# A change to a kernel

A Trainium2 kernel in Tile for eight cores. Each change is traced through the code before it is run; then its result is given, and at the end why.

## The inputs

From the reference program:

~~~python
kernel_name = 'mk_flamingo_gated_d1_seqx_r2_70709e'
~~~

The reference program's inputs, by name, type and shape, before any split over the cores:

~~~text
x: bfloat16 [2, 1024, 2048]
ctx_4096: bfloat16 [2, 2048, 2048]
g_xattn: bfloat16 [1]
g_ffn: bfloat16 [1]
L0_xattn_x1_scale: bfloat16 [1]
L0_xattn_x1_zp: bfloat16 [1]
L0_xattn_x2_scale: bfloat16 [1]
L0_xattn_x2_zp: bfloat16 [1]
L0_ffn_A: bfloat16 [4, 16, 2048]
L0_ffn_B: bfloat16 [4, 2048, 16]
L0_ffn_Wr: bfloat16 [4, 2048]
~~~

## The kernel

This version passes the check below.

~~~python
import concourse.bass as bass
import concourse.tile as tile
from concourse import mybir
from concourse.libnrt import ArmIdentity, get_dma_mask_from_physical
from concourse.masks import make_identity
BF = mybir.dt.bfloat16
F32 = mybir.dt.float32
U16 = mybir.dt.uint16
ALU = mybir.AluOpType
ACTF = mybir.ActivationFunctionType
ENG = mybir.EngineType
AX = mybir.AxisListType
NARM = 128
PA = {a.logical: a.pa for a in (ArmIdentity(k, n=NARM) for k in range(NARM))}
def mask_to(src, dst):
    return get_dma_mask_from_physical(PA[src].phys, PA[dst].phys)
def input_shard_spec():
    return {
        "x": ("core_a", None, None),
        "ctx_4096": ("core_a", None, ("core_b", "hbm")),
        "L0_ffn_B": (None, ("core_b", "hbm"), None),
    }
def kernel(tc, ins, outs):
    nc = tc.nc
    x, ctx = ins["x"], ins["ctx_4096"]
    A, Bm, Wr = ins["L0_ffn_A"], ins["L0_ffn_B"], ins["L0_ffn_Wr"]
    out = outs[0]
    D = 2048
    NT = 8
    NS = 512
    KT = 16
    groups = [list(range(8))]
    import contextlib
    with contextlib.ExitStack() as st:
        cp = st.enter_context(tc.sbuf_pool(name="const", bufs=1))
        big = st.enter_context(tc.sbuf_pool(name="big", bufs=1))
        xp = st.enter_context(tc.sbuf_pool(name="xp", bufs=2))
        qp = st.enter_context(tc.sbuf_pool(name="qp", bufs=2))
        wk = st.enter_context(tc.sbuf_pool(name="wk", bufs=2))
        sm = st.enter_context(tc.sbuf_pool(name="sm", bufs=3))
        ps_a = st.enter_context(tc.psum_pool(name="psa", bufs=2))
        ps_t = st.enter_context(tc.psum_pool(name="pst", bufs=3))
        ps_s = st.enter_context(tc.psum_pool(name="pss", bufs=1))
        pid = nc.sync.partition_id()
        j = pid % 4
        ident = cp.tile([128, 128], BF, name="ident")
        make_identity(nc, ident[:])
        sc = cp.tile([1, 8], BF, name="sc")
        nc.vector.memset(sc[:], 0.0)
        for i, k in enumerate(["L0_xattn_x1_scale", "L0_xattn_x1_zp", "L0_xattn_x2_scale", "L0_xattn_x2_zp", "g_xattn", "g_ffn"]):
            nc.scalar.dma_start(sc[0:1, i:i + 1], ins[k][:].unsqueeze(0))
        ones = cp.tile([1, 128], BF, name="ones")
        nc.vector.memset(ones[:], 1.0)
        scp = ps_s.tile([128, 512], F32, name="small")
        nc.tensor.matmul(scp[:, 0:8], ones[:], sc[:], start=True, stop=True)
        scb = cp.tile([128, 8], F32, name="scb")
        nc.vector.tensor_copy(scb[:], scp[:, 0:8])
        s1, z1, s2, z2 = (scb[:, i:i + 1] for i in range(4))
        inv = cp.tile([128, 2], F32, name="inv")
        nc.vector.reciprocal(inv[:, 0:1], s1)
        nc.vector.reciprocal(inv[:, 1:2], s2)
        th = cp.tile([128, 2], F32, name="th")
        nc.scalar.activation(th[:], scb[:, 4:6], ACTF.Tanh)
        kx = cp.tile([128, 1], F32, name="kx")
        nc.vector.tensor_scalar(kx[:], th[:, 0:1], s1, s2, ALU.mult, ALU.mult)
        kf = cp.tile([128, 1], F32, name="kf")
        nc.vector.tensor_scalar(kf[:], th[:, 1:2], 4.0, None, ALU.mult)
        eps = cp.tile([128, 1], F32, name="eps")
        nc.vector.memset(eps[:], 1e-5)
        q2 = big.tile([128, KT, NS], BF, name="q2")
        ctxv = ctx[0].rearrange("(kt p) n -> p kt n", p=128)
        for c in range(4):
            cc = xp.tile([128, 4, NS], BF, name="cc")
            nc.sync.dma_start(cc[:], ctxv[:, c * 4:(c + 1) * 4, :])
            cu = xp.tile([128, 4, NS], U16, name="cu")
            nc.vector.tensor_scalar(cu[:], cc[:], inv[:, 1:2], z2, ALU.mult, ALU.add)
            nc.vector.tensor_scalar(q2[:, c * 4:(c + 1) * 4, :], cu[:], 255.0, z2, ALU.min, ALU.subtract)
        xr = big.tile([128, NT, NS], BF, name="xr")
        nc.sync.dma_start(xr[:], x[0].rearrange("(t p) c -> p t c", p=128)[:, :, bass.ds(j * NS, NS)])
        wn = big.tile([68, D], BF, name="wn")
        nc.scalar.dma_start(wn[0:64, :], A.rearrange("e r i -> (e r) i"))
        nc.scalar.dma_start(wn[64:68, :], Wr[:, :])
        ws = big.tile([68, NS], BF, name="ws")
        nc.sync.dma_start(ws[0:64, :], A.rearrange("e r i -> (e r) i")[:, bass.ds(j * NS, NS)])
        nc.sync.dma_start(ws[64:68, :], Wr[:, bass.ds(j * NS, NS)])
        wt = cp.tile([128, 4, 68], BF, name="wt")
        for i in range(4):
            tp = ps_t.tile([128, 8, 128], BF, name="tp")
            nc.tensor.transpose(tp[:, 0, 0:68], ws[:, i * 128:(i + 1) * 128], ident[0:68, 0:68])
            nc.vector.tensor_copy(wt[:, i, :], tp[:, 0, 0:68])
        wnf = big.tile([68, 128], F32, name="wnf")
        csum = cp.tile([68, 1], F32, name="csum")
        nc.vector.reduce_sum(csum[:], wn[:], axis=AX.X)
        nc.vector.memset(wnf[:], 1.0)
        nc.vector.tensor_scalar(wnf[:], wnf[:], csum[:], None, ALU.mult)
        idf = cp.tile([128, 128], F32, name="idf")
        nc.vector.tensor_copy(idf[:], ident[:])
        csp = ps_s.tile([128, 512], F32, name="small")
        nc.tensor.matmul(csp[:, 0:68], wnf[:], idf[0:68, 0:68], start=True, stop=True)
        cs = cp.tile([128, 68], F32, name="cs")
        nc.scalar.copy(cs[:], csp[:, 0:68])
        bn = big.tile([128, 4, 4, 16], BF, name="bn")
        for e in range(4):
            nc.scalar.dma_start(bn[:, e, :, :], Bm[e].rearrange("(p o) r -> p o r", p=128))
        bt = cp.tile([64, NS], BF, name="bt")
        bnr = big.tile([128, 4, 4, 16], BF, name="bnr")
        nc.vector.tensor_copy(bnr[:].rearrange("p o e r -> p e o r"), bn[:])
        for o in range(4):
            tp = ps_t.tile([128, 8, 128], BF, name="tp")
            nc.tensor.transpose(tp[0:64, 0, :], bnr[:, o, :, :].rearrange("p e r -> p (e r)"), ident[:])
            nc.vector.tensor_copy(bt[:].rearrange("k (p o) -> k p o", o=4)[:, :, o], tp[0:64, 0, :])
        pay = [cp.tile([128, 70], F32, name=f"pay{t}") for t in range(NT)]
        rcv = [cp.tile([128, 3, 70], F32, name=f"rcv{t}") for t in range(NT)]
        gath = [big.tile([128, 8, NS], BF, name=f"gath{t}") for t in range(NT)]
        with tc.collective(replica_groups=groups, sems=2 * NT,
                           shared_outs=[r[:] for r in rcv] + [g[:] for g in gath]) as cc_:
            def send_stats(t):
                for arm in tc.SwitchCoreId([ENG.Pool], n=NARM):
                    me = arm.logical
                    grp = me - me % 4
                    for d in range(1, 4):
                        to = grp + (me % 4 + d) % 4
                        cc_.remote_dma(rcv[t][:, d - 1, :], pay[t][:], remote_sem=cc_.sems[t],
                                       pid=PA[to].pnc, routing_id=PA[to].rid, dma_engine_mask=mask_to(me, to))
                cc_.wait_inc(cc_.sems[t], 48, acquire=[rcv[t][:]])
            def send_out(t, ot):
                for arm in tc.SwitchCoreId([ENG.Pool, ENG.SP], n=NARM):
                    me = arm.logical
                    root = me - me % 8
                    cc_.remote_dma(gath[t][:, me % 8, :], ot[:], remote_sem=cc_.sems[NT + t],
                                   pid=PA[root].pnc, routing_id=PA[root].rid, dma_engine_mask=mask_to(me, root))
                    if me == root:
                        total = sum(bin(mask_to(root + r, root)).count("1") for r in range(8))
                        cc_.wait_inc(cc_.sems[NT + t], total, acquire=[gath[t][:]])
                        for b in range(2):
                            nc.sync.dma_start(out[b, t * 128:(t + 1) * 128, :], gath[t][:, b * 4:(b + 1) * 4, :].rearrange("p r c -> p (r c)"))
            for t in range(NT):
                xt = xp.tile([128, D], BF, name="xt")
                nc.sync.dma_start(xt[:], x[0, t * 128:(t + 1) * 128, :])
                stt = sm.tile([128, 4, 6], F32, name="stt")
                for i in range(4):
                    nc.vector.bn_stats(stt[:, i, :], xt[:, i * 512:(i + 1) * 512])
                mv = sm.tile([128, 2], F32, name="mv")
                nc.vector.bn_aggr(mv[:], stt[:].rearrange("p a b -> p (a b)"))
                sd = sm.tile([128, 1], F32, name="sd")
                nc.scalar.activation(sd[:], mv[:, 1:2], ACTF.Sqrt, bias=eps[:])
                rs = sm.tile([128, 1], F32, name="rs")
                nc.vector.reciprocal(rs[:], sd[:])
                qa = sm.tile([128, 1], F32, name="qa")
                nc.vector.tensor_scalar(qa[:], rs[:], inv[:, 0:1], None, ALU.mult)
                qb = sm.tile([128, 1], F32, name="qb")
                nc.vector.tensor_tensor(qb[:], mv[:, 0:1], qa[:], ALU.mult)
                nc.vector.tensor_tensor(qb[:], z1, qb[:], ALU.subtract)
                xu = xp.tile([128, D], U16, name="xu")
                nc.vector.tensor_scalar(xu[:], xt[:], qa[:], qb[:], ALU.mult, ALU.add)
                xq = xp.tile([128, D], BF, name="xq")
                nc.vector.tensor_scalar(xq[:], xu[:], 255.0, z1, ALU.min, ALU.subtract)
                q1 = qp.tile([128, KT, 128], BF, name="q1")
                for h in range(2):
                    tp = ps_t.tile([128, 8, 128], BF, name="tp")
                    for i in range(8):
                        nc.tensor.transpose(tp[:, i, :], xq[:, (h * 8 + i) * 128:(h * 8 + i + 1) * 128], ident[:])
                    nc.scalar.copy(q1[:, h * 8:(h + 1) * 8, :], tp[:])
                at = ps_a.tile([128, NS], F32, name="at")
                for k in range(KT):
                    nc.tensor.matmul(at[:], q1[:, k, :], q2[:, k, :], start=(k == 0), stop=(k == KT - 1))
                x2 = wk.tile([128, NS], F32, name="x2")
                nc.vector.scalar_tensor_tensor(x2[:], at[:], kx[:], xr[:, t, :], ALU.mult, ALU.add)
                x2b = wk.tile([128, NS], BF, name="x2b")
                nc.scalar.activation(x2b[:], x2[:], ACTF.Copy, accum_out=pay[t][:, 68:69])
                sqj = wk.tile([128, NS], BF, name="sqj")
                nc.scalar.activation(sqj[:], x2[:], ACTF.Square, accum_out=pay[t][:, 69:70])
                tp = ps_t.tile([128, 8, 128], BF, name="tp")
                for i in range(4):
                    nc.tensor.transpose(tp[:, i, :], x2b[:, i * 128:(i + 1) * 128], ident[:])
                x2t = wk.tile([128, 4, 128], BF, name="x2t")
                nc.scalar.copy(x2t[:], tp[:, 0:4, :])
                mp = ps_s.tile([128, 512], F32, name="small")
                for i in range(4):
                    nc.tensor.matmul(mp[:, 0:68], x2t[:, i, :], wt[:, i, :], start=(i == 0), stop=(i == 3))
                nc.scalar.copy(pay[t][:, 0:68], mp[:, 0:68])
                send_stats(t)
                tot = sm.tile([128, 70], F32, name="tot")
                nc.vector.reduce_sum(tot[:], rcv[t][:].rearrange("p s c -> p c s"), axis=AX.X)
                nc.vector.tensor_tensor(tot[:], tot[:], pay[t][:], ALU.add)
                mq = sm.tile([128, 2], F32, name="mq")
                nc.vector.tensor_scalar(mq[:], tot[:, 68:70], 1.0 / D, None, ALU.mult)
                nm = sm.tile([128, 2], F32, name="nm")
                nc.vector.tensor_scalar(nm[:, 0:1], mq[:, 0:1], -1.0, None, ALU.mult)
                nc.vector.scalar_tensor_tensor(nm[:, 1:2], mq[:, 0:1], nm[:, 0:1], mq[:, 1:2], ALU.mult, ALU.add)
                nc.scalar.activation(nm[:, 1:2], nm[:, 1:2], ACTF.Sqrt, bias=eps[:])
                r2 = sm.tile([128, 1], F32, name="r2")
                nc.vector.reciprocal(r2[:], nm[:, 1:2])
                y = sm.tile([128, 68], F32, name="y")
                nc.vector.scalar_tensor_tensor(y[:], cs[:], nm[:, 0:1], tot[:, 0:68], ALU.mult, ALU.add)
                l8 = sm.tile([128, 8], F32, name="l8")
                nc.vector.memset(l8[:, 4:8], -3.0e38)
                nc.vector.tensor_scalar(l8[:, 0:4], y[:, 64:68], r2[:], None, ALU.mult)
                m8 = sm.tile([128, 8], F32, name="m8")
                nc.vector.max(m8[:], l8[:])
                nm1 = sm.tile([128, 1], F32, name="nm1")
                nc.vector.tensor_scalar(nm1[:], m8[:, 0:1], -1.0, None, ALU.mult)
                ex = sm.tile([128, 4], F32, name="ex")
                nc.scalar.activation(ex[:], l8[:, 0:4], ACTF.Exp, bias=nm1[:])
                ge = sm.tile([128, 4], F32, name="ge")
                sg = sm.tile([128, 1], F32, name="sg")
                nc.vector.scalar_tensor_tensor(ge[:], l8[:, 0:4], m8[:, 1:2], ex[:], ALU.is_ge, ALU.mult, accum_out=sg[:])
                rg = sm.tile([128, 1], F32, name="rg")
                nc.vector.reciprocal(rg[:], sg[:])
                nc.vector.tensor_scalar(rg[:], rg[:], r2[:], kf[:], ALU.mult, ALU.mult)
                nc.vector.tensor_scalar(ge[:], ge[:], rg[:], None, ALU.mult)
                gm = sm.tile([128, 4, 16], BF, name="gm")
                nc.vector.tensor_tensor(gm[:], y[:, 0:64].rearrange("p (e r) -> p e r", e=4), ge[:].unsqueeze(2).to_broadcast([128, 4, 16]), ALU.mult)
                tp2 = ps_t.tile([128, 8, 128], BF, name="tp")
                nc.tensor.transpose(tp2[0:64, 0, :], gm[:].rearrange("p e r -> p (e r)"), ident[:])
                gt = sm.tile([64, 128], BF, name="gt")
                nc.scalar.copy(gt[:], tp2[0:64, 0, :])
                dl = ps_a.tile([128, NS], F32, name="dl")
                nc.tensor.matmul(dl[:], gt[:], bt[:], start=True, stop=True)
                ot = wk.tile([128, NS], BF, name="ot")
                nc.vector.tensor_tensor(ot[:], dl[:], x2[:], ALU.add)
                send_out(t, ot)
~~~

## The check

Each version is built for the chip and then run in the instruction-level simulator with its race detector on. The run must end, and the outputs must be finite and agree with the reference within bounds. A version can fail by a data race, a semaphore race, a deadlock, NaN or inf, wrong values, a read of memory that it has not written, or a refusal by the build. The simulator fills memory that was never written with NaN and refuses most reads of bytes that still belong to an earlier tile. Tile gives a tile its slot at its first write; tiles of one tag take their slots in the order in which the code first writes them, while other ready work may be reordered; a deadlock over slots is found when the kernel is built. The race detector takes semaphore waits and drains, with what follows from them, as order. Queue order serves between TensorE's matmuls and transposes, except in the row-tile case below; on another engine it does not order a compute instruction's write after an earlier compute instruction's read, whatever the distance. It also counts as data races, when nothing orders them, two engines on one PSUM bank and 32-partition quadrant, reads included; two matmuls from different row tiles of one tiling mode into one bank and quadrant; and two Pool instructions in which different Q7 cores both read or both write the same 16 partitions, the cores being counted from each operand's start partition. A wait on an engine's compute instruction covers its earlier compute instructions. Most reads of SBUF or PSUM bytes last written under another tensor's name are refused, padding included.

## Change 1, to the kernel above

~~~diff
--- before.py
+++ after.py
@@ -1,3 +1,4 @@
+import contextlib
 import concourse.bass as bass
 import concourse.tile as tile
 from concourse import mybir
@@ -12,6 +13,10 @@
 AX = mybir.AxisListType
 NARM = 128
 PA = {a.logical: a.pa for a in (ArmIdentity(k, n=NARM) for k in range(NARM))}
+D = 2048
+NT = 8
+NS = 512
+SSQ, MID, NEGM, POSM, LOG, PW = 0, 1, 65, 66, 67, 71
 def mask_to(src, dst):
     return get_dma_mask_from_physical(PA[src].phys, PA[dst].phys)
 def input_shard_spec():
@@ -25,198 +30,317 @@
     x, ctx = ins["x"], ins["ctx_4096"]
     A, Bm, Wr = ins["L0_ffn_A"], ins["L0_ffn_B"], ins["L0_ffn_Wr"]
     out = outs[0]
-    D = 2048
-    NT = 8
-    NS = 512
-    KT = 16
     groups = [list(range(8))]
-    import contextlib
     with contextlib.ExitStack() as st:
         cp = st.enter_context(tc.sbuf_pool(name="const", bufs=1))
-        big = st.enter_context(tc.sbuf_pool(name="big", bufs=1))
-        xp = st.enter_context(tc.sbuf_pool(name="xp", bufs=2))
-        qp = st.enter_context(tc.sbuf_pool(name="qp", bufs=2))
-        wk = st.enter_context(tc.sbuf_pool(name="wk", bufs=2))
-        sm = st.enter_context(tc.sbuf_pool(name="sm", bufs=3))
+        w2 = st.enter_context(tc.sbuf_pool(name="w2", bufs=2))
+        w3 = st.enter_context(tc.sbuf_pool(name="w3", bufs=3))
         ps_a = st.enter_context(tc.psum_pool(name="psa", bufs=2))
-        ps_t = st.enter_context(tc.psum_pool(name="pst", bufs=3))
-        ps_s = st.enter_context(tc.psum_pool(name="pss", bufs=1))
-        pid = nc.sync.partition_id()
-        j = pid % 4
-        ident = cp.tile([128, 128], BF, name="ident")
+        ps_d = st.enter_context(tc.psum_pool(name="psd", bufs=1))
+        ps_q = st.enter_context(tc.psum_pool(name="psq", bufs=1))
+        ps_t = st.enter_context(tc.psum_pool(name="pst", bufs=2))
+        ps_s = st.enter_context(tc.psum_pool(name="pss", bufs=2))
+        def T(name, shape, dt=F32):
+            return cp.tile(shape, dt, name=name)
+        sc = T("sc", [1, 8], BF)
+        nc.vector.memset(sc[:], 0.0)
+        for i, k in enumerate(["L0_xattn_x1_scale", "L0_xattn_x2_scale", "L0_xattn_x1_zp", "L0_xattn_x2_zp", "g_xattn", "g_ffn"]):
+            nc.gpsimd.dma_start(sc[0:1, i:i + 1], ins[k][:].unsqueeze(0))
+        xt = [T(f"xt{t}", [128, NS], BF) for t in range(2)] + [T("xtr", [128, 6, NS], BF)]
+        cc = [T(f"cc{q}", [128, 4, NS], BF) for q in range(4)]
+        xr = T("xr", [128, NT, NS], BF)
+        wn = T("wn", [68, D], BF)
+        ws = T("ws", [68, NS], BF)
+        bn = T("bn", [128, 4, 4, 16], BF)
+        own = x[0].rearrange("(t j r) (q c) -> j (r q) t c", j=4, r=32, q=4)
+        Af = A.rearrange("e r i -> (e r) i")
+        for arm in tc.SwitchCoreId([ENG.SP], n=NARM):
+            j = arm.logical % 4
+            nc.sync.dma_start(xt[0][:], own[j, :, 0, :])
+            nc.sync.dma_start(xt[1][:], own[j, :, 1, :])
+        ctxv = ctx[0].rearrange("(q i p) n -> q p i n", q=4, p=128)
+        for q in range(4):
+            nc.sync.dma_start(cc[q][:], ctxv[q])
+        for arm in tc.SwitchCoreId([ENG.SP], n=NARM):
+            j = arm.logical % 4
+            nc.sync.dma_start(xt[2][:], own[j, :, 2:8, :])
+            nc.sync.dma_start(ws[0:64, :], Af[:, j * NS:(j + 1) * NS])
+            nc.sync.dma_start(ws[64:68, :], Wr[:, j * NS:(j + 1) * NS])
+            nc.sync.dma_start(xr[:], x[0].rearrange("(t p) c -> p t c", p=128)[:, :, j * NS:(j + 1) * NS])
+        nc.sync.dma_start(wn[0:64, :], Af)
+        nc.sync.dma_start(wn[64:68, :], Wr[:, :])
+        for e in range(4):
+            nc.sync.dma_start(bn[:, e, :, :], Bm[e].rearrange("(p o) r -> p o r", p=128))
+        ident = T("ident", [128, 128], BF)
         make_identity(nc, ident[:])
-        sc = cp.tile([1, 8], BF, name="sc")
-        nc.vector.memset(sc[:], 0.0)
-        for i, k in enumerate(["L0_xattn_x1_scale", "L0_xattn_x1_zp", "L0_xattn_x2_scale", "L0_xattn_x2_zp", "g_xattn", "g_ffn"]):
-            nc.scalar.dma_start(sc[0:1, i:i + 1], ins[k][:].unsqueeze(0))
-        ones = cp.tile([1, 128], BF, name="ones")
+        mk = T("mk", [128, 128])
+        nc.gpsimd.memset(mk[:], 0.25)
+        nc.gpsimd.affine_select(out=mk[:], in_=mk[:], compare_op=ALU.is_ge, fill=0.0, base=0,
+                                pattern=[[-4, 32], [0, 4]], channel_multiplier=1)
+        nc.gpsimd.affine_select(out=mk[:], in_=mk[:], compare_op=ALU.is_ge, fill=0.0, base=3,
+                                pattern=[[4, 32], [0, 4]], channel_multiplier=-1)
+        ones = T("ones", [1, 128], BF)
         nc.vector.memset(ones[:], 1.0)
-        scp = ps_s.tile([128, 512], F32, name="small")
+        zz = T("zz", [128, NS], BF)
+        nc.vector.memset(zz[:], 0.0)
+        eps = T("eps", [128, 1])
+        nc.vector.memset(eps[:], 1e-5)
+        tots = [T(f"tot{t}", [128, PW + 4]) for t in range(NT)]
+        for t in range(NT):
+            nc.gpsimd.memset(tots[t][:, PW:PW + 4], -3.0e38)
+        wt = T("wt", [128, 4, 70], BF)
+        nc.gpsimd.memset(wt[:, :, 64:65], -1.0 / D)
+        nc.gpsimd.memset(wt[:, :, 65:66], 1.0 / D)
+        scb = T("scb", [128, 8])
+        inv = T("inv", [128, 2])
+        z1, z2 = scb[:, 2:3], scb[:, 3:4]
+        kx = T("kx", [128, 1])
+        kf = T("kf", [128, 1])
+        q2 = cc
+        bt = T("bt", [64, NS], BF)
+        q1 = [T(f"q1_{t}", [128, 4, 32, 4, 4], BF) for t in range(NT)]
+        rcv = [T(f"rcv{t}", [128, 4, PW]) for t in range(NT)]
+        gath = [T(f"gath{t}", [128, 8, NS], BF) for t in range(NT)]
+        st.enter_context(tc.manual_schedule(engines={ENG.PE, ENG.DVE, ENG.Activation, ENG.Pool, ENG.SP}))
+        cx = st.enter_context(tc.collective(replica_groups=groups, sems=3 * NT,
+                                            shared_outs=[b[:] for b in q1 + rcv + gath]))
+        def group_send(sem, src, dst):
+            for arm in tc.SwitchCoreId([ENG.Pool], n=NARM):
+                me = arm.logical
+                grp = me - me % 4
+                dsts = [bass.Dst(dst[:, me % 4], rid=PA[p].rid, pnc=PA[p].pnc, write_sem=sem.sem)
+                        for p in range(grp, grp + 4)]
+                masks = {mask_to(me, p) for p in range(grp, grp + 4)}
+                cx.remote_dma_fused([bass.RemoteDMATransfer(dma_engine_mask=min(masks, key=lambda m: bin(m).count("1")),
+                                                            src=bass.Src(src), dsts=dsts)])
+            cx.wait_inc(sem, 64, acquire=[dst[:]])
+        def root_send(t, ot):
+            sem = cx.sems[2 * NT + t]
+            for arm in tc.SwitchCoreId([ENG.Pool, ENG.SP], n=NARM):
+                me = arm.logical
+                root = me - me % 8
+                cx.remote_dma(gath[t][:, me % 8, :], ot[:], remote_sem=sem,
+                              pid=PA[root].pnc, routing_id=PA[root].rid, dma_engine_mask=mask_to(me, root))
+                if me == root:
+                    total = sum(bin(mask_to(root + r, root)).count("1") for r in range(8))
+                    cx.wait_inc(sem, total, acquire=[gath[t][:]])
+                    for b in range(2):
+                        nc.sync.dma_start(out[b, t * 128:(t + 1) * 128, :],
+                                          gath[t][:, b * 4:(b + 1) * 4, :].rearrange("p r c -> p (r c)"))
+        dum = ps_d.tile([128, NS], F32, name="dl")
+        def warm(n):
+            for _ in range(n):
+                nc.tensor.matmul(dum[:], zz[:, 0:128], zz[:], start=True, stop=True)
+        prep = {}
+        def prep_stats(ts):
+            n = len(ts)
+            u = ts[0]
+            mv = T(f"mv{u}", [128, n, 2])
+            for i, t in enumerate(ts):
+                src = xt[t][:] if t < 2 else xt[2][:, t - 2, :]
+                s6 = T(f"bs{t}", [128, 6])
+                nc.vector.bn_stats(s6[:], src)
+                nc.vector.bn_aggr(mv[:, i, :], s6[:])
+            sq = T(f"psq{u}", [128, n])
+            nc.vector.tensor_tensor(sq[:], mv[:, :, 0], mv[:, :, 0], ALU.mult)
+            nc.vector.tensor_tensor(mv[:, :, 1], mv[:, :, 1], sq[:], ALU.add)
+            pst = ps_s.tile([128, 128], F32, name="small")
+            nc.tensor.matmul(pst[:, 0:2 * n], mk[:], mv[:].rearrange("p a b -> p (a b)"), start=True, stop=True)
+            pm = pst[:, 0:2 * n].rearrange("p (a b) -> p a b", b=2)
+            m = T(f"pm{u}", [128, n])
+            nc.vector.tensor_copy(m[:], pm[:, :, 0])
+            m2 = T(f"pm2{u}", [128, n])
+            nc.vector.tensor_tensor(m2[:], m[:], m[:], ALU.mult)
+            v = T(f"pv{u}", [128, n])
+            nc.vector.tensor_tensor(v[:], pm[:, :, 1], m2[:], ALU.subtract)
+            nc.vector.tensor_scalar(v[:], v[:], 0.0, None, ALU.max)
+            lv = T(f"plv{u}", [128, n])
+            nc.scalar.activation(lv[:], v[:], ACTF.Ln, bias=eps[:])
+            rs = T(f"prs{u}", [128, n])
+            nc.scalar.activation(rs[:], lv[:], ACTF.Exp, scale=-0.5)
+            prep[u] = (m, rs)
+        def prep_quant(ts):
+            n = len(ts)
+            u = ts[0]
+            m, rs = prep[u]
+            qa = T(f"qa{u}", [128, n])
+            nc.vector.tensor_scalar(qa[:], rs[:], inv[:, 0:1], None, ALU.mult)
+            qb = T(f"qb{u}", [128, n])
+            nc.vector.tensor_tensor(qb[:], m[:], qa[:], ALU.mult)
+            nc.vector.tensor_scalar(qb[:], qb[:], -1.0, z1, ALU.mult, ALU.add)
+            for i, t in enumerate(ts):
+                src = xt[t][:] if t < 2 else xt[2][:, t - 2, :]
+                xu = w2.tile([128, NS], U16, name="xu")
+                nc.vector.tensor_scalar(xu[:], src, qa[:, i:i + 1], qb[:, i:i + 1], ALU.mult, ALU.add)
+                xq = w2.tile([128, NS], BF, name="xq")
+                nc.vector.tensor_scalar(xq[:], xu[:], 255.0, z1, ALU.min, ALU.subtract)
+                prep["q", t] = xq
+        def prep_send(t):
+            xq = prep["q", t]
+            tp = ps_q.tile([128, 4, 128], BF, name="tq")
+            for i in range(4):
+                nc.tensor.transpose(tp[:, i, :], xq[:, i * 128:(i + 1) * 128], ident[:])
+            qu = w3.tile([128, 32, 4, 4], BF, name="qu")
+            nc.scalar.copy(qu[:].rearrange("p r i q -> p i r q"), tp[:].rearrange("p i (r q) -> p i r q", q=4))
+            group_send(cx.sems[t], qu[:], q1[t])
+        def ctx_quant(q):
+            cu = w2.tile([128, 4, NS], U16, name="cu")
+            nc.vector.tensor_scalar(cu[:], cc[q][:], inv[:, 1:2], z2, ALU.mult, ALU.add)
+            nc.vector.tensor_scalar(q2[q][:], cu[:], 255.0, z2, ALU.min, ALU.subtract)
+        acc, x2b, x2t, pays, gs = {}, {}, {}, {}, {}
+        def main(t, q):
+            if q == 0:
+                acc[t] = ps_a.tile([128, NS], F32, name="at")
+            for i in range(4):
+                nc.tensor.matmul(acc[t][:], q1[t][:].rearrange("p j r i q -> p (j r) i q")[:, :, i, q], q2[q][:, i, :],
+                                 start=(q == 0 and i == 0), stop=(q == 3 and i == 3))
+        def s1(t):
+            x2b[t] = w3.tile([128, NS], BF, name="x2b")
+            nc.vector.scalar_tensor_tensor(x2b[t][:], acc[t][:], kx[:], xr[:, t, :], ALU.mult, ALU.add)
+        def s2(t):
+            pays[t] = T(f"pay{t}", [128, PW])
+            tp = ps_t.tile([128, 4, 128], BF, name="tp")
+            for i in range(4):
+                nc.tensor.transpose(tp[:, i, :], x2b[t][:, i * 128:(i + 1) * 128], ident[:])
+            x2t[t] = w2.tile([128, 4, 128], BF, name="x2t")
+            nc.scalar.copy(x2t[t][:], tp[:])
+            sqj = w2.tile([128, NS], BF, name="sqj")
+            nc.scalar.activation(sqj[:], x2b[t][:], ACTF.Square, scale=float(D) ** -0.5, accum_out=pays[t][:, SSQ:SSQ + 1])
+        def s3(t):
+            mp = ps_s.tile([128, 128], F32, name="small")
+            for i in range(4):
+                nc.tensor.matmul(mp[:, 0:70], x2t[t][:, i, :], wt[:, i, :], start=(i == 0), stop=(i == 3))
+            nc.vector.tensor_copy(pays[t][:, 1:PW], mp[:, 0:70])
+            group_send(cx.sems[NT + t], pays[t][:], rcv[t])
+        def g1(t):
+            y = tots[t]
+            nc.vector.reduce_sum(y[:, 0:PW], rcv[t][:].rearrange("p s c -> p c s"), axis=AX.X)
+            nv = T(f"nv{t}", [128, 1])
+            nc.vector.tensor_scalar(nv[:], y[:, NEGM:NEGM + 1], y[:, POSM:POSM + 1], None, ALU.mult)
+            nc.vector.tensor_scalar(nv[:], nv[:], y[:, SSQ:SSQ + 1], 0.0, ALU.add, ALU.max)
+            lv = T(f"lv{t}", [128, 1])
+            nc.scalar.activation(lv[:], nv[:], ACTF.Ln, bias=eps[:])
+            rs = T(f"rs{t}", [128, 1])
+            nc.scalar.activation(rs[:], lv[:], ACTF.Exp, scale=-0.5)
+            m8 = T(f"m8{t}", [128, 8])
+            nc.vector.max(m8[:], y[:, LOG:LOG + 8])
+            dd = T(f"dd{t}", [128, 4])
+            nc.vector.tensor_scalar(dd[:], y[:, LOG:LOG + 4], m8[:, 0:1], None, ALU.subtract)
+            ex = T(f"ex{t}", [128, 4])
+            nc.scalar.activation(ex[:], dd[:], ACTF.Exp, scale=rs[:])
+            gs[t] = (m8, rs, ex)
+        def g2(t):
+            y = tots[t]
+            m8, rs, ex = gs[t]
+            ge = T(f"ge{t}", [128, 4])
+            sg = T(f"sg{t}", [128, 1])
+            nc.vector.scalar_tensor_tensor(ge[:], y[:, LOG:LOG + 4], m8[:, 1:2], ex[:], ALU.is_ge, ALU.mult, accum_out=sg[:])
+            gm = T(f"gm{t}", [128, 4, 16], BF)
+            nc.vector.tensor_tensor(gm[:], y[:, MID:MID + 64].rearrange("p (e r) -> p e r", e=4),
+                                    ge[:].unsqueeze(2).to_broadcast([128, 4, 16]), ALU.mult)
+            f = T(f"f{t}", [128, 1])
+            nc.vector.reciprocal(f[:], sg[:])
+            nc.vector.tensor_scalar(f[:], f[:], rs[:], kf[:], ALU.mult, ALU.mult)
+            gs[t] = (gm, f)
+        def s5(t):
+            gm, f = gs[t]
+            tp = ps_t.tile([128, 4, 128], BF, name="tp")
+            nc.tensor.transpose(tp[0:64, 0, :], gm[:].rearrange("p e r -> p (e r)"), ident[:])
+            gt = T(f"gt{t}", [64, 128], BF)
+            nc.scalar.copy(gt[:], tp[0:64, 0, :])
+            gs[t] = (gt, f)
+        def s6(t):
+            gt, f = gs[t]
+            dl = ps_d.tile([128, NS], F32, name="dl")
+            nc.tensor.matmul(dl[:], gt[:], bt[:], start=True, stop=True)
+            ot = w3.tile([128, NS], BF, name="ot")
+            nc.vector.scalar_tensor_tensor(ot[:], dl[:], f[:], x2b[t][:], ALU.mult, ALU.add)
+            root_send(t, ot)
+        warm(2)
+        scp = ps_s.tile([128, 128], F32, name="small")
         nc.tensor.matmul(scp[:, 0:8], ones[:], sc[:], start=True, stop=True)
-        scb = cp.tile([128, 8], F32, name="scb")
         nc.vector.tensor_copy(scb[:], scp[:, 0:8])
-        s1, z1, s2, z2 = (scb[:, i:i + 1] for i in range(4))
-        inv = cp.tile([128, 2], F32, name="inv")
-        nc.vector.reciprocal(inv[:, 0:1], s1)
-        nc.vector.reciprocal(inv[:, 1:2], s2)
-        th = cp.tile([128, 2], F32, name="th")
-        nc.scalar.activation(th[:], scb[:, 4:6], ACTF.Tanh)
-        kx = cp.tile([128, 1], F32, name="kx")
-        nc.vector.tensor_scalar(kx[:], th[:, 0:1], s1, s2, ALU.mult, ALU.mult)
-        kf = cp.tile([128, 1], F32, name="kf")
-        nc.vector.tensor_scalar(kf[:], th[:, 1:2], 4.0, None, ALU.mult)
-        eps = cp.tile([128, 1], F32, name="eps")
-        nc.vector.memset(eps[:], 1e-5)
-        q2 = big.tile([128, KT, NS], BF, name="q2")
-        ctxv = ctx[0].rearrange("(kt p) n -> p kt n", p=128)
-        for c in range(4):
-            cc = xp.tile([128, 4, NS], BF, name="cc")
-            nc.sync.dma_start(cc[:], ctxv[:, c * 4:(c + 1) * 4, :])
-            cu = xp.tile([128, 4, NS], U16, name="cu")
-            nc.vector.tensor_scalar(cu[:], cc[:], inv[:, 1:2], z2, ALU.mult, ALU.add)
-            nc.vector.tensor_scalar(q2[:, c * 4:(c + 1) * 4, :], cu[:], 255.0, z2, ALU.min, ALU.subtract)
-        xr = big.tile([128, NT, NS], BF, name="xr")
-        nc.sync.dma_start(xr[:], x[0].rearrange("(t p) c -> p t c", p=128)[:, :, bass.ds(j * NS, NS)])
-        wn = big.tile([68, D], BF, name="wn")
-        nc.scalar.dma_start(wn[0:64, :], A.rearrange("e r i -> (e r) i"))
-        nc.scalar.dma_start(wn[64:68, :], Wr[:, :])
-        ws = big.tile([68, NS], BF, name="ws")
-        nc.sync.dma_start(ws[0:64, :], A.rearrange("e r i -> (e r) i")[:, bass.ds(j * NS, NS)])
-        nc.sync.dma_start(ws[64:68, :], Wr[:, bass.ds(j * NS, NS)])
-        wt = cp.tile([128, 4, 68], BF, name="wt")
-        for i in range(4):
-            tp = ps_t.tile([128, 8, 128], BF, name="tp")
-            nc.tensor.transpose(tp[:, 0, 0:68], ws[:, i * 128:(i + 1) * 128], ident[0:68, 0:68])
-            nc.vector.tensor_copy(wt[:, i, :], tp[:, 0, 0:68])
-        wnf = big.tile([68, 128], F32, name="wnf")
-        csum = cp.tile([68, 1], F32, name="csum")
-        nc.vector.reduce_sum(csum[:], wn[:], axis=AX.X)
-        nc.vector.memset(wnf[:], 1.0)
-        nc.vector.tensor_scalar(wnf[:], wnf[:], csum[:], None, ALU.mult)
-        idf = cp.tile([128, 128], F32, name="idf")
-        nc.vector.tensor_copy(idf[:], ident[:])
-        csp = ps_s.tile([128, 512], F32, name="small")
-        nc.tensor.matmul(csp[:, 0:68], wnf[:], idf[0:68, 0:68], start=True, stop=True)
-        cs = cp.tile([128, 68], F32, name="cs")
-        nc.scalar.copy(cs[:], csp[:, 0:68])
-        bn = big.tile([128, 4, 4, 16], BF, name="bn")
-        for e in range(4):
-            nc.scalar.dma_start(bn[:, e, :, :], Bm[e].rearrange("(p o) r -> p o r", p=128))
-        bt = cp.tile([64, NS], BF, name="bt")
-        bnr = big.tile([128, 4, 4, 16], BF, name="bnr")
-        nc.vector.tensor_copy(bnr[:].rearrange("p o e r -> p e o r"), bn[:])
-        for o in range(4):
-            tp = ps_t.tile([128, 8, 128], BF, name="tp")
-            nc.tensor.transpose(tp[0:64, 0, :], bnr[:, o, :, :].rearrange("p e r -> p (e r)"), ident[:])
-            nc.vector.tensor_copy(bt[:].rearrange("k (p o) -> k p o", o=4)[:, :, o], tp[0:64, 0, :])
-        pay = [cp.tile([128, 70], F32, name=f"pay{t}") for t in range(NT)]
-        rcv = [cp.tile([128, 3, 70], F32, name=f"rcv{t}") for t in range(NT)]
-        gath = [big.tile([128, 8, NS], BF, name=f"gath{t}") for t in range(NT)]
-        with tc.collective(replica_groups=groups, sems=2 * NT,
-                           shared_outs=[r[:] for r in rcv] + [g[:] for g in gath]) as cc_:
-            def send_stats(t):
-                for arm in tc.SwitchCoreId([ENG.Pool], n=NARM):
-                    me = arm.logical
-                    grp = me - me % 4
-                    for d in range(1, 4):
-                        to = grp + (me % 4 + d) % 4
-                        cc_.remote_dma(rcv[t][:, d - 1, :], pay[t][:], remote_sem=cc_.sems[t],
-                                       pid=PA[to].pnc, routing_id=PA[to].rid, dma_engine_mask=mask_to(me, to))
-                cc_.wait_inc(cc_.sems[t], 48, acquire=[rcv[t][:]])
-            def send_out(t, ot):
-                for arm in tc.SwitchCoreId([ENG.Pool, ENG.SP], n=NARM):
-                    me = arm.logical
-                    root = me - me % 8
-                    cc_.remote_dma(gath[t][:, me % 8, :], ot[:], remote_sem=cc_.sems[NT + t],
-                                   pid=PA[root].pnc, routing_id=PA[root].rid, dma_engine_mask=mask_to(me, root))
-                    if me == root:
-                        total = sum(bin(mask_to(root + r, root)).count("1") for r in range(8))
-                        cc_.wait_inc(cc_.sems[NT + t], total, acquire=[gath[t][:]])
-                        for b in range(2):
-                            nc.sync.dma_start(out[b, t * 128:(t + 1) * 128, :], gath[t][:, b * 4:(b + 1) * 4, :].rearrange("p r c -> p (r c)"))
-            for t in range(NT):
-                xt = xp.tile([128, D], BF, name="xt")
-                nc.sync.dma_start(xt[:], x[0, t * 128:(t + 1) * 128, :])
-                stt = sm.tile([128, 4, 6], F32, name="stt")
-                for i in range(4):
-                    nc.vector.bn_stats(stt[:, i, :], xt[:, i * 512:(i + 1) * 512])
-                mv = sm.tile([128, 2], F32, name="mv")
-                nc.vector.bn_aggr(mv[:], stt[:].rearrange("p a b -> p (a b)"))
-                sd = sm.tile([128, 1], F32, name="sd")
-                nc.scalar.activation(sd[:], mv[:, 1:2], ACTF.Sqrt, bias=eps[:])
-                rs = sm.tile([128, 1], F32, name="rs")
-                nc.vector.reciprocal(rs[:], sd[:])
-                qa = sm.tile([128, 1], F32, name="qa")
-                nc.vector.tensor_scalar(qa[:], rs[:], inv[:, 0:1], None, ALU.mult)
-                qb = sm.tile([128, 1], F32, name="qb")
-                nc.vector.tensor_tensor(qb[:], mv[:, 0:1], qa[:], ALU.mult)
-                nc.vector.tensor_tensor(qb[:], z1, qb[:], ALU.subtract)
-                xu = xp.tile([128, D], U16, name="xu")
-                nc.vector.tensor_scalar(xu[:], xt[:], qa[:], qb[:], ALU.mult, ALU.add)
-                xq = xp.tile([128, D], BF, name="xq")
-                nc.vector.tensor_scalar(xq[:], xu[:], 255.0, z1, ALU.min, ALU.subtract)
-                q1 = qp.tile([128, KT, 128], BF, name="q1")
-                for h in range(2):
-                    tp = ps_t.tile([128, 8, 128], BF, name="tp")
-                    for i in range(8):
-                        nc.tensor.transpose(tp[:, i, :], xq[:, (h * 8 + i) * 128:(h * 8 + i + 1) * 128], ident[:])
-                    nc.scalar.copy(q1[:, h * 8:(h + 1) * 8, :], tp[:])
-                at = ps_a.tile([128, NS], F32, name="at")
-                for k in range(KT):
-                    nc.tensor.matmul(at[:], q1[:, k, :], q2[:, k, :], start=(k == 0), stop=(k == KT - 1))
-                x2 = wk.tile([128, NS], F32, name="x2")
-                nc.vector.scalar_tensor_tensor(x2[:], at[:], kx[:], xr[:, t, :], ALU.mult, ALU.add)
-                x2b = wk.tile([128, NS], BF, name="x2b")
-                nc.scalar.activation(x2b[:], x2[:], ACTF.Copy, accum_out=pay[t][:, 68:69])
-                sqj = wk.tile([128, NS], BF, name="sqj")
-                nc.scalar.activation(sqj[:], x2[:], ACTF.Square, accum_out=pay[t][:, 69:70])
-                tp = ps_t.tile([128, 8, 128], BF, name="tp")
-                for i in range(4):
-                    nc.tensor.transpose(tp[:, i, :], x2b[:, i * 128:(i + 1) * 128], ident[:])
-                x2t = wk.tile([128, 4, 128], BF, name="x2t")
-                nc.scalar.copy(x2t[:], tp[:, 0:4, :])
-                mp = ps_s.tile([128, 512], F32, name="small")
-                for i in range(4):
-                    nc.tensor.matmul(mp[:, 0:68], x2t[:, i, :], wt[:, i, :], start=(i == 0), stop=(i == 3))
-                nc.scalar.copy(pay[t][:, 0:68], mp[:, 0:68])
-                send_stats(t)
-                tot = sm.tile([128, 70], F32, name="tot")
-                nc.vector.reduce_sum(tot[:], rcv[t][:].rearrange("p s c -> p c s"), axis=AX.X)
-                nc.vector.tensor_tensor(tot[:], tot[:], pay[t][:], ALU.add)
-                mq = sm.tile([128, 2], F32, name="mq")
-                nc.vector.tensor_scalar(mq[:], tot[:, 68:70], 1.0 / D, None, ALU.mult)
-                nm = sm.tile([128, 2], F32, name="nm")
-                nc.vector.tensor_scalar(nm[:, 0:1], mq[:, 0:1], -1.0, None, ALU.mult)
-                nc.vector.scalar_tensor_tensor(nm[:, 1:2], mq[:, 0:1], nm[:, 0:1], mq[:, 1:2], ALU.mult, ALU.add)
-                nc.scalar.activation(nm[:, 1:2], nm[:, 1:2], ACTF.Sqrt, bias=eps[:])
-                r2 = sm.tile([128, 1], F32, name="r2")
-                nc.vector.reciprocal(r2[:], nm[:, 1:2])
-                y = sm.tile([128, 68], F32, name="y")
-                nc.vector.scalar_tensor_tensor(y[:], cs[:], nm[:, 0:1], tot[:, 0:68], ALU.mult, ALU.add)
-                l8 = sm.tile([128, 8], F32, name="l8")
-                nc.vector.memset(l8[:, 4:8], -3.0e38)
-                nc.vector.tensor_scalar(l8[:, 0:4], y[:, 64:68], r2[:], None, ALU.mult)
-                m8 = sm.tile([128, 8], F32, name="m8")
-                nc.vector.max(m8[:], l8[:])
-                nm1 = sm.tile([128, 1], F32, name="nm1")
-                nc.vector.tensor_scalar(nm1[:], m8[:, 0:1], -1.0, None, ALU.mult)
-                ex = sm.tile([128, 4], F32, name="ex")
-                nc.scalar.activation(ex[:], l8[:, 0:4], ACTF.Exp, bias=nm1[:])
-                ge = sm.tile([128, 4], F32, name="ge")
-                sg = sm.tile([128, 1], F32, name="sg")
-                nc.vector.scalar_tensor_tensor(ge[:], l8[:, 0:4], m8[:, 1:2], ex[:], ALU.is_ge, ALU.mult, accum_out=sg[:])
-                rg = sm.tile([128, 1], F32, name="rg")
-                nc.vector.reciprocal(rg[:], sg[:])
-                nc.vector.tensor_scalar(rg[:], rg[:], r2[:], kf[:], ALU.mult, ALU.mult)
-                nc.vector.tensor_scalar(ge[:], ge[:], rg[:], None, ALU.mult)
-                gm = sm.tile([128, 4, 16], BF, name="gm")
-                nc.vector.tensor_tensor(gm[:], y[:, 0:64].rearrange("p (e r) -> p e r", e=4), ge[:].unsqueeze(2).to_broadcast([128, 4, 16]), ALU.mult)
-                tp2 = ps_t.tile([128, 8, 128], BF, name="tp")
-                nc.tensor.transpose(tp2[0:64, 0, :], gm[:].rearrange("p e r -> p (e r)"), ident[:])
-                gt = sm.tile([64, 128], BF, name="gt")
-                nc.scalar.copy(gt[:], tp2[0:64, 0, :])
-                dl = ps_a.tile([128, NS], F32, name="dl")
-                nc.tensor.matmul(dl[:], gt[:], bt[:], start=True, stop=True)
-                ot = wk.tile([128, NS], BF, name="ot")
-                nc.vector.tensor_tensor(ot[:], dl[:], x2[:], ALU.add)
-                send_out(t, ot)
+        nc.vector.reciprocal(inv[:], scb[:, 0:2])
+        warm(3)
+        prep_stats([0])
+        ctx_quant(0)
+        prep_quant([0])
+        warm(4)
+        prep_send(0)
+        prep_stats([1])
+        ctx_quant(1)
+        prep_quant([1])
+        warm(2)
+        prep_send(1)
+        ga = T("ga", [128, 2])
+        nc.vector.tensor_scalar(ga[:], scb[:, 4:6], 0.0, None, ALU.abs_max)
+        te = T("te", [128, 2])
+        nc.scalar.activation(te[:], ga[:], ACTF.Exp, scale=-2.0)
+        tn = T("tn", [128, 2])
+        nc.vector.tensor_scalar(tn[:], te[:], -1.0, 1.0, ALU.mult, ALU.add)
+        nc.vector.tensor_scalar(te[:], te[:], 1.0, None, ALU.add)
+        nc.vector.reciprocal(te[:], te[:])
+        nc.vector.tensor_tensor(tn[:], tn[:], te[:], ALU.mult)
+        sgn = T("sgn", [128, 2])
+        nc.vector.tensor_scalar(sgn[:], scb[:, 4:6], 0.0, 2.0, ALU.is_ge, ALU.mult)
+        nc.vector.tensor_scalar(sgn[:], sgn[:], -1.0, None, ALU.add)
+        nc.vector.tensor_tensor(tn[:], tn[:], sgn[:], ALU.mult)
+        nc.vector.tensor_scalar(kx[:], tn[:, 0:1], scb[:, 0:1], scb[:, 1:2], ALU.mult, ALU.mult)
+        nc.vector.tensor_scalar(kf[:], tn[:, 1:2], 4.0, None, ALU.mult)
+        ctx_quant(2)
+        ctx_quant(3)
+        def weights():
+            csum = T("csum", [68, 1])
+            nc.scalar.activation(wn[:], wn[:], ACTF.Copy, scale=1.0 / D, accum_out=csum[:])
+            wc = T("wc", [68, NS], BF)
+            nc.vector.tensor_scalar(wc[:], ws[:], csum[:], None, ALU.subtract)
+            tp = ps_t.tile([128, 4, 128], BF, name="tp")
+            for i in range(4):
+                nc.tensor.transpose(tp[:, i, 0:68], wc[:, i * 128:(i + 1) * 128], ident[0:68, 0:68])
+            nc.vector.tensor_copy(wt[:, :, 0:64], tp[:, :, 0:64])
+            nc.vector.tensor_copy(wt[:, :, 66:70], tp[:, :, 64:68])
+        def expert_out():
+            bnr = T("bnr", [128, 4, 4, 16], BF)
+            nc.vector.tensor_copy(bnr[:].rearrange("p o e r -> p e o r"), bn[:])
+            tp = ps_t.tile([128, 4, 128], BF, name="tp")
+            for o in range(4):
+                nc.tensor.transpose(tp[0:64, o, :], bnr[:, o, :, :].rearrange("p e r -> p (e r)"), ident[:])
+            nc.scalar.copy(bt[:].rearrange("k (p o) -> k o p", o=4), tp[0:64, :, :])
+        for t in range(NT + 2):
+            a, b = t - 1, t - 2
+            live = t < NT
+            if live:
+                main(t, 0)
+            if 0 <= b:
+                g1(b)
+            if 0 <= a < NT:
+                s1(a)
+                s2(a)
+            if live:
+                main(t, 1)
+            if t == 1:
+                weights()
+            if 0 <= b:
+                g2(b)
+            if 0 <= a < NT:
+                s3(a)
+            if live:
+                main(t, 2)
+            if 0 <= b:
+                s5(b)
+            if live:
+                main(t, 3)
+            if t == 1:
+                expert_out()
+            if 0 <= b:
+                s6(b)
+            if t == 0:
+                prep_stats([2, 3])
+                prep_quant([2, 3])
+                prep_send(2)
+            if t == 1:
+                prep_send(3)
+                prep_stats([4, 5, 6, 7])
+                prep_quant([4, 5, 6, 7])
+            if 2 <= t < 6:
+                prep_send(t + 2)
~~~

### Trace

1. The diff, in order.
 - Constants move to module level; `SSQ, MID, NEGM, POSM, LOG, PW = 0, 1, 65, 66, 67, 71` is new.
 - Pools become `cp` (1), `w2` (2), `w3` (3) and PSUM `psa` 2, `psd` 1, `psq` 1, `pst` 2, `pss` 2.
 - Loads: `xt`, `cc`, `xr`, `wn`, `ws`, `bn` on SP, scalars on Pool. Each core loads only its own 32 rows of every 128-row tile.
 - New constants `mk`, `zz`, `tots`, and `wt` with 70 columns.
 - `tc.manual_schedule` over PE, DVE, Activation, Pool and SP; collective with `3 * NT` semaphores; `q1`, `rcv`, `gath` shared.
 - `group_send` (fused, wait 64) and `root_send`.
 - `warm`, `prep_stats`, `prep_quant`, `prep_send`, `ctx_quant`, `main`, `s1` to `s6`, `g1`, `g2`; Tanh and Sqrt are replaced by Exp and Ln.
 - A skewed main loop of `NT + 2` = 10 trips.

2. PSUM space. Tags are `at` 2, `dl` 1, `tq` 1, `tp` 2, `small` 2, which is 8. `at` and `dl` are 512 fp32 = 2 KiB each; `tq` and `tp` are 4 x 128 x 2 = 1 KiB, padded to a bank. The total is 8 banks, exactly what the Trainium skill's PSUM page gives. It fits.

3. SBUF space. `gath` 64 KiB, `q1` 32, `cc` 16, `rcv` about 9, `xr` 8, `xt` 8, `wn` 4, `tots` about 2.5, `w2` 2 x (4+1+1+1+1) = 16, `w3` 3 x 3 = 9, and small tiles. This is near 180 KiB with padding, under the 208 KiB usable; not close.

4. Do the layouts of the distributed quantisation agree? `own` gives partition p = 4r+q with column c of quarter q. The row stride of 2048 is four quarter strides of 512, so `(r q)` is regular. The transpose of chunk i puts c%128 on partitions, and `qu[p, r, i, q]` is stored. `main` takes `[:, :, i, q]` with a step of 16 over `(j r)`, 128 rows, against `cc[q][:, i, :]`, which is context row q*512+i*128+p. Both contract the same index. It agrees.

5. Do the statistics agree? `mk` keeps 0.25 where 0 <= p-4a <= 3, so the fp32 matmul averages the four quarters' mean and mean square. Payload: column 0 is sum x²/D, 1..64 the middle terms, 65 and 66 minus and plus the mean, 67..70 the logits. `mp[:, 0:70]` fills 1..70, matching `PW` = 71. `y[:, LOG:LOG + 8]` is 67..74, the last four written by the Pool memset of `tots`. The weights subtract csum, so the mean correction is folded in. The algebra holds.

6. Do the semaphores line up? `sems[t]`, `sems[8+t]`, `sems[16+t]` are 24 distinct. Four senders, self included, at 16 each give 64. The passing code waited 48 for three senders in the group, the same 16. The self mask's popcount is not printed, so this stays a small uncertainty rather than a fault.

7. Slots of `w3`. `qu` has three slots; each is read by the send of its own `prep_send`, before the next write. `x2b[t]` is written in s1 at trip t+1 and last read in s6 at trip t+2. At trip t+2, s1(t+1) writes the second live tile, so three slots suffice.

8. Slots of `dl`. `dum` is written by `warm` only, all before the loop, and then released to the first `dl` in `s6(0)`. Each later `dl` follows the read of the previous one in the order written. This closes.

9. Slots of `xq`: `xq = w2.tile([128, NS], BF, name="xq")`, and `w2` has `bufs=2`. The writer is DVE in `prep_quant`; the readers are the four PE transposes of `prep_send(t)`.
 - Before the loop: xq0 takes slot 0 and is read by `prep_send(0)`; xq1 takes slot 1 and is read by `prep_send(1)`.
 - t = 0: `prep_quant([2, 3])` writes xq2 and xq3, whose predecessors have been read. `prep_send(2)` follows.
 - t = 1: `prep_send(3)` reads xq3. Then `prep_quant([4, 5, 6, 7])` writes four tiles: xq4 takes slot 0, xq5 slot 1, xq6 needs the slot of xq4, xq7 that of xq5.
 - xq4's only reads are in `prep_send(4)`, called by `if 2 <= t < 6: prep_send(t + 2)` at the end of trip t = 2.

10. Could PE reach `prep_send(4)` while DVE holds at the write of xq6? The schedule is manual for PE and DVE, so each takes its instructions as written. At t = 2, PE meets `main(2, 0)`, then `s2(1)`, whose transposes read `x2b[1]`. That tile is written by `s1(1)`, `nc.vector.scalar_tensor_tensor(x2b[t][:], ...)`, on DVE, which is written after `prep_quant([4, 5, 6, 7])`. So DVE holds at xq6 for the transposes of xq4; PE holds at `s2(1)` for `x2b[1]`; `x2b[1]` stands behind xq6 on DVE. The cycle closes inside one core, whatever the peers do.

11. Could a slot be freed another way? A tile's release depends on all its accessors, and `prep["q", t] = xq` is read nowhere but in `prep_send`. `xu` also has two slots, but each is consumed by the next line, so it does not help or hurt. Only four `xq` slots would hold tiles 4 to 7 as written, and there are two. The cycle stands.

12. Remaining places. `bnr` and `weights()` at t = 1 come before `s3(0)` reads `wt`, and `expert_out()` before `s6(0)` at t = 2. PSUM reads of bf16 by ACT and DVE are legal on the Trainium skill's PSUM page, and no Pool instruction touches PSUM. `Copy` in place on `wn` has one later use, the accumulated `csum`.

13. Weighing. The `xq` cycle depends on no timing: four first writes into two slots, with the first read of the four placed behind DVE work that follows them. Such a slot deadlock is found when the kernel is built, before any value or race could be seen. The self-mask count of step 6 would also end as a hang. The forecast is a deadlock over the `xq` slots at trip t = 1.

Verdict before the run: it deadlocks (chance of passing: 4 in 100).

### Result

The version deadlocked.

~~~text
concourse.bass_interp.DeadlockException: Deadlock detected!
Tile xq_1915 (needed by I-1916, InstTensorScalarPtr from kernel.py::176) is waiting for a slot of tag 'xq' (without tag= or offset=, a tile's tag is its name) of pool 'w2' (bufs=2); all of that tag's slots are held by xq_1907, xq_1911.
If the tiles on a line above must be live at the same time, raise bufs= for their tag or give some of them another tag.
Core 0, ins I-1918, InstTensorScalarPtr from kernel.py::174 deadlocked waiting for instruction I-1916, InstTensorScalarPtr from kernel.py::176 to start in instruction I-1918
Core 0, ins I-1920, InstTensorScalarPtr from kernel.py::176 deadlocked waiting for instruction I-1918, InstTensorScalarPtr from kernel.py::174 to complete in instruction I-1920
Core 0, ins I-1920, InstTensorScalarPtr from kernel.py::176 deadlocked waiting for instruction I-1916, InstTensorScalarPtr from kernel.py::176 to start in instruction I-1920
Core 0, ins I-1926, InstTensorReduce from kernel.py::217 deadlocked waiting for instruction I-1920, InstTensorScalarPtr from kernel.py::176 to start in instruction I-1926
Core 0, ins I-1928, InstTensorScalarPtr from kernel.py::219 deadlocked waiting for instruction I-1926, InstTensorReduce from kernel.py::217 to complete in instruction I-1928
Core 0, ins I-1929, InstTensorScalarPtr from kernel.py::220 deadlocked waiting for instruction I-1928, InstTensorScalarPtr from kernel.py::219 to complete in instruction I-1929
Core 0, ins I-1929, InstTensorScalarPtr from kernel.py::220 deadlocked waiting for instruction I-1926, InstTensorReduce from kernel.py::217 to complete in instruction I-1929
Core 0, ins I-1931, InstActivation from kernel.py::222 deadlocked waiting for instruction I-1929, InstTensorScalarPtr from kernel.py::220 to complete in instruction I-1931
Core 0, ins I-1933, InstActivation from kernel.py::224 deadlocked waiting for instruction I-1931, InstActivation from kernel.py::222 to complete in instruction I-1933
[cut]
~~~

## Trying a fix

Steps 9 to 11 already found this. In the message, `xq_1915`, needed by I-1916, is xq6, while `xq_1907` and `xq_1911` are xq4 and xq5, holding both slots of `w2` (bufs=2). The cut list's I-1926 is DVE work queued behind that write.

~~~diff
--- before.py
+++ after.py
@@ -173,5 +173,5 @@
                 xu = w2.tile([128, NS], U16, name="xu")
                 nc.vector.tensor_scalar(xu[:], src, qa[:, i:i + 1], qb[:, i:i + 1], ALU.mult, ALU.add)
-                xq = w2.tile([128, NS], BF, name="xq")
+                xq = T(f"xq{t}", [128, NS], BF)
                 nc.vector.tensor_scalar(xq[:], xu[:], 255.0, z1, ALU.min, ALU.subtract)
                 prep["q", t] = xq
~~~

Each of the eight `xq` tiles gets its own tag in `cp`, so no write waits for a later `prep_send`. The names are unique. Space grows by 8 - 2 = 6 KiB, from about 184 to 190 KiB, below 208. The other reused tags release their slots by earlier lines. The weight left over is on the 64-count waits of the fused sends, on races and on values, none of which the first run reached. Chance of passing: 77 in 100.

The patched version stopped with an error in the simulator.

~~~text
concourse.bass_interp.WorkerFailure: Worker process crashed during simulation: 1 (exit code 1), 2 (exit code 1), 3 (exit code 1), 4 (exit code 1), 5 (exit code 1), 7 (exit code 1), 8 (exit code 1)
Worker 1 raised NotImplementedError: DVE TensorScalarPtr out=[dt.float32@ga_1339_set:[[2, 128], [1, 2]]] in=[dt.float32@scb_951_set+4:[[8, 128], [1, 2]], 0] op0=AluOpType.abs_max reverse0=False op1=AluOpType.bypass reverse1=False apply_transpose=False is_tensor_scalar_addr=False is_scalar_tensor_tensor=False is_tensor_tensor_scan=False negate_second_output=False  update:S[DVE_88]++1 layer=timed_kernel: abs_max has no VectorE implementation on trn2 (neuron-cc rejects it); use GpSimd
(The other workers' errors are in this exception's `raised`, and on stderr.)
~~~

### A second try, on top of the first

The first fault is gone: the build no longer reports the `xq` slots, and the simulator ran until a second fault, hidden before, showed. Worker 1 raises NotImplementedError for a DVE TensorScalarPtr whose output is `ga_1339` and whose input is `scb_951` from element 4, two columns: the line that change 1 added with `ALU.abs_max`, run on `nc.vector`. The message says that VectorE on trn2 has no such operation. Six further workers crashed too, but their errors are not printed; they likely stopped at the same line. The repair has to supply the absolute value of the two gates, since Exp with scale -2.0 relies on it to stay bounded. Multiplying by -1.0 and taking the maximum with `scb[:, 4:6]` gives it exactly, keeps the work on DVE and needs no new tile. No other printed line uses `abs_max`.

~~~diff
--- before.py
+++ after.py
@@ -274,5 +274,6 @@
         prep_send(1)
         ga = T("ga", [128, 2])
-        nc.vector.tensor_scalar(ga[:], scb[:, 4:6], 0.0, None, ALU.abs_max)
+        nc.vector.tensor_scalar(ga[:], scb[:, 4:6], -1.0, None, ALU.mult)
+        nc.vector.tensor_tensor(ga[:], ga[:], scb[:, 4:6], ALU.max)
         te = T("te", [128, 2])
         nc.scalar.activation(te[:], ga[:], ACTF.Exp, scale=-2.0)
~~~

max(-g, g) is |g| for either sign, and mult and max on `nc.vector` already occur elsewhere. The second instruction works in place on `ga`, as a later line does on `tn`, and Exp then reads the finished tile. No space is added. Still unproved are the 64-count waits, above all the self-send within them, the order of the remote increments, and the values with `x2b` kept in bf16; these carry the weight against it. Chance of passing: 74 in 100.

The patched version passed the check.

The run passes, though not on a chip: the `xq` cycle is gone, VectorE accepts the replacement for `abs_max`, and the 64-count waits are met. That the other six workers stopped at the same line was a guess, marked as likely. Both patches cure their faults and add no order. The price is 6 KiB of SBUF and one more DVE instruction. Four `xq` slots, the number in step 11, are an untested alternative.

## Why change 1 failed

The rule is Tile's slot rule: a tile's first write needs a free slot, and a slot frees only after the tile's readers. The message shows the write that waits and the two tiles that hold the slots. Before the change, the transposes that read an `xq` tile stood in the same trip, ahead of the next write of that tag, so two slots were enough.

The second fault has its rule in the second message: `abs_max` has no VectorE implementation on trn2. The earlier kernel took no absolute value, since it used `ACTF.Tanh`.

On a chip. The build stops while the instructions are being ordered, so no program exists and nothing reaches a chip.

The trace in hindsight. The forecast was right, and steps 9 to 11 decided it. The trace did not see the second fault, the operation `abs_max` on VectorE, which the slot deadlock hid.

Step 12 is false where it puts `bnr` before `s3(0)`: `bnr` is written in `expert_out()`, which stands after `s3(0)` in trip t = 1. Only `weights()` comes before it, and `bt` is still ready for `s6(0)`, so the forecast is not touched. Step 1 is too wide in "Each core loads only its own 32 rows": that holds for `xt`, while `xr` takes 512 columns of all rows. Step 1 also lists `s1` to `s6`, but no `s4` is defined.

Step 6 left the self mask's popcount open. The patched version passed with `group_send` unchanged, so the count of 64 is reached and the hang that step 13 held possible does not occur.

To carry over. When a change computes several tiles of one tag ahead of their readers under a manual schedule, count the first writes before the first reader against `bufs`, and check whether that reader's engine waits on work queued behind the blocked write. Check as well that the engine implements each operation that the change brings in.
